# ScalarE evacuation of the three aggregation banks: one "closed" bank copied out and cleared, its offsets loaded ahead, and the per-tile offset table cut to four rows

A Trainium2 kernel in raw Bass, reviewed for correctness before it was run.

## The reference

~~~python
import numpy as np
import jax
import jax.numpy as jnp
def _softmax(x, axis=-1):
    return jax.nn.softmax(x, axis=axis)
def _gelu(x):
    return jax.nn.gelu(x, approximate=True)
def _silu(x):
    return jax.nn.silu(x)
def _sigmoid(x):
    return jax.nn.sigmoid(x)
def _layernorm(x, axis=-1, eps=1e-05):
    m = jnp.mean(x, axis=axis, keepdims=True)
    v = jnp.var(x, axis=axis, keepdims=True)
    return (x - m) / jnp.sqrt(v + eps)
def _scatter_add(tgt, idx, src, axis=0):
    return tgt.at[idx].add(src)
def _segment_sum(src, seg, n):
    return jax.ops.segment_sum(src, seg, n)
kernel_name = 'mk_gnn_ffn_d1_gnn_r8_3f4dca'
def setup_inputs(seed: int=0):
    np.random.seed(seed)
    _w = jnp.asarray
    def _rec_inputs():
        import jax
        import jax.numpy as jnp
        _gk = jax.random.key(seed)
        x = -0.0003713 + 1 * jax.random.normal(jax.random.fold_in(_gk, 1), (6250, 256), jnp.float32)
        src = jax.random.randint(jax.random.fold_in(_gk, 2), (100000,), 0, 6250, jnp.int32)
        dst = jnp.minimum((6250 * jax.random.uniform(jax.random.fold_in(_gk, 3), (100000,)) ** 2.0).astype(jnp.int32), 49999)
        _o = jnp.argsort(dst, stable=True)
        src = src[_o]
        dst = dst[_o]
        return (x, src, dst)
    x, src, dst = _rec_inputs()
    def _L0_gnn_setup():
        import jax, jax.numpy as jnp
        import numpy as np
        N = 6250
        E = 125000
        IN = 256
        H = 4
        D = 64
        OUT = 256
        key = jax.random.key(seed)
        k0, k1, k2, k3, k4 = jax.random.split(key, 5)
        x = jax.random.normal(k0, (N, IN), dtype=jnp.float32)
        edge_index = jax.random.randint(k1, (2, E), 0, N, dtype=jnp.int32)
        W = jax.random.normal(k2, (H, IN, D), dtype=jnp.float32) * 0.05
        attn = jax.random.normal(k3, (H, 2 * D), dtype=jnp.float32) * 0.05
        W_out = jax.random.normal(k4, (H * D, OUT), dtype=jnp.float32) * 0.05
        return {'x': x, 'edge_index': edge_index, 'W': W, 'attn': attn, 'W_out': W_out}
    _L0_gnn_all = _L0_gnn_setup()
    _L0_gnn_in = {k: v for k, v in _L0_gnn_all.items() if k in ('W', 'attn', 'W_out')}
    del _L0_gnn_all
    def _L0_ffn_setup():
        import jax, jax.numpy as jnp
        import numpy as np
        NUM_EXPERTS = 8
        TOP_K = 2
        B, S, D = (8, 1024, 256)
        def _moe(tokens, router_w, w1, b1, w2, b2):
            N = tokens.shape[0]
            E = router_w.shape[0]
            logits = tokens.astype(jnp.float32) @ router_w.astype(jnp.float32).T
            probs = jax.nn.softmax(logits, axis=-1)
            rw, re = jax.lax.top_k(probs, TOP_K)
            if TOP_K > 1:
                rw = rw / jnp.maximum(rw.sum(-1, keepdims=True), 1e-12)
            rw = rw.astype(tokens.dtype)
            combine = jnp.zeros((N, E), tokens.dtype).at[jnp.arange(N)[:, None], re].set(rw)
            out = tokens
            for e in range(E):
                h = jax.nn.gelu(tokens @ w1[e] + b1[e], approximate=False)
                y = h @ w2[e] + b2[e]
                out = out + combine[:, e:e + 1] * y
            return out
        key = jax.random.key(seed)
        ks = jax.random.split(key, 4)
        scale = 1.0 / np.sqrt(D).astype(np.float32)
        return {'input_embeddings': jax.random.normal(ks[0], (B, S, D), jnp.float32), 'router_w': jax.random.normal(ks[1], (NUM_EXPERTS, D), jnp.float32) * scale, 'w1': jax.random.normal(ks[2], (NUM_EXPERTS, D, D), jnp.float32) * scale, 'b1': jnp.zeros((NUM_EXPERTS, D), jnp.float32), 'w2': jax.random.normal(ks[3], (NUM_EXPERTS, D, D), jnp.float32) * scale, 'b2': jnp.zeros((NUM_EXPERTS, D), jnp.float32)}
    _L0_ffn_all = _L0_ffn_setup()
    _L0_ffn_in = {k: v for k, v in _L0_ffn_all.items() if k in ('router_w', 'w1', 'b1', 'w2', 'b2')}
    del _L0_ffn_all
    return {'x': x, 'src': src, 'dst': dst, 'L0_gnn_W': _L0_gnn_in['W'], 'L0_gnn_attn': _L0_gnn_in['attn'], 'L0_gnn_W_out': _L0_gnn_in['W_out'], 'L0_ffn_router_w': _L0_ffn_in['router_w'], 'L0_ffn_w1': _L0_ffn_in['w1'], 'L0_ffn_b1': _L0_ffn_in['b1'], 'L0_ffn_w2': _L0_ffn_in['w2'], 'L0_ffn_b2': _L0_ffn_in['b2']}
def reference(x, src, dst, L0_gnn_W, L0_gnn_attn, L0_gnn_W_out, L0_ffn_router_w, L0_ffn_w1, L0_ffn_b1, L0_ffn_w2, L0_ffn_b2):
    import jax
    import jax.numpy as jnp
    def _L0_gnn_ref(x, edge_index, W, attn, W_out):
        import jax, jax.numpy as jnp
        import numpy as np
        N = 6250
        E = 125000
        IN = 256
        H = 4
        D = 64
        OUT = 256
        src, dst = (edge_index[0], edge_index[1])
        h = jnp.einsum('ni,hid->nhd', x, W)
        h_src = h[src]
        h_dst = h[dst]
        a_src, a_dst = (attn[:, :D], attn[:, D:])
        e = jnp.einsum('ehd,hd->eh', h_src, a_src) + jnp.einsum('ehd,hd->eh', h_dst, a_dst)
        e = jnp.where(e > 0, e, 0.2 * e)
        e_max = jax.ops.segment_max(e, dst, num_segments=N)
        e_stable = jnp.minimum(e - e_max[dst], 20.0)
        alpha = jnp.exp(e_stable)
        alpha_sum = jax.ops.segment_sum(alpha, dst, num_segments=N)
        alpha_norm = alpha / (alpha_sum[dst] + 1e-08)
        msg = alpha_norm[:, :, None] * h_src
        out_h = jax.ops.segment_sum(msg, dst, num_segments=N)
        return out_h.reshape(N, H * D) @ W_out
    def _L0_ffn_ref(input_embeddings, router_w, w1, b1, w2, b2):
        import jax, jax.numpy as jnp
        import numpy as np
        NUM_EXPERTS = 8
        TOP_K = 2
        B, S, D = (8, 1024, 256)
        def _moe(tokens, router_w, w1, b1, w2, b2):
            N = tokens.shape[0]
            E = router_w.shape[0]
            logits = tokens.astype(jnp.float32) @ router_w.astype(jnp.float32).T
            probs = jax.nn.softmax(logits, axis=-1)
            rw, re = jax.lax.top_k(probs, TOP_K)
            if TOP_K > 1:
                rw = rw / jnp.maximum(rw.sum(-1, keepdims=True), 1e-12)
            rw = rw.astype(tokens.dtype)
            combine = jnp.zeros((N, E), tokens.dtype).at[jnp.arange(N)[:, None], re].set(rw)
            out = tokens
            for e in range(E):
                h = jax.nn.gelu(tokens @ w1[e] + b1[e], approximate=False)
                y = h @ w2[e] + b2[e]
                out = out + combine[:, e:e + 1] * y
            return out
        b, s, d = input_embeddings.shape
        tokens = input_embeddings.reshape(b * s, d)
        return _moe(tokens, router_w, w1, b1, w2, b2).reshape(b, s, d)
    edge_index = jnp.stack([src, dst])
    x = x + _L0_gnn_ref(_layernorm(x, axis=-1), edge_index, L0_gnn_W, L0_gnn_attn, L0_gnn_W_out)
    x = x + _L0_ffn_ref(_layernorm(x, axis=-1)[None], L0_ffn_router_w, L0_ffn_w1, L0_ffn_b1, L0_ffn_w2, L0_ffn_b2)[0]
    return x
_drawn_inputs = setup_inputs
def setup_inputs(seed=0):
    import zlib
    import numpy as np
    out = dict(_drawn_inputs(seed))
    spreads = {'L0_ffn_b1': (0.0, 0.328), 'L0_ffn_b2': (0.0, 0.1)}
    factors = {}
    for name, (base, spread) in spreads.items():
        noise = np.random.default_rng([zlib.crc32(name.encode()), seed]).standard_normal(out[name].shape)
        drawn = base * np.exp(spread * noise) if base else spread * noise
        out[name] = jnp.asarray(drawn.astype(out[name].dtype))
    for name, factor in factors.items():
        out[name] = (out[name] * factor).astype(out[name].dtype)
    return out
~~~

## The kernel before

This version passed the check below.

Parts that the change does not touch are left out, as marked.

~~~python
from contextlib import ExitStack
import concourse.bass as bass
from concourse import mybir
F32 = mybir.dt.float32
F32R = mybir.dt.float32r
BF16 = mybir.dt.bfloat16
I32 = mybir.dt.int32
U32 = mybir.dt.uint32
ALU = mybir.AluOpType
ACT = mybir.ActivationFunctionType
AX = mybir.AxisListType.X
ENG = mybir.EngineType
P = 128
BIG = 1.0e30
EPS = 1e-5
Q = 125
BT = 16
def gnn_ffn_kernel(nc, x, src, dst, W, attn, W_out, rw, w1, b1, w2, b2, out):
    N, D = x.shape
    E = src.shape[0]
    H, _, DH = W.shape
    NE = rw.shape[0]
    KC = D // P
    HW = DH + 1
    ROW = H * HW
    WIDE = ROW + H
    NB = N // Q
    CH = 800
    NCH = E // CH
    assert NB * Q == N and NCH * CH == E and NCH <= P and NB <= P
    TILES = (E + (P - 1) * NB) // P
    NBAT = -(-max(TILES, (E + P * NB) // P) // BT)
    NTS = NBAT * BT
    G = -(-(NTS + 1) // P)
    GT = G * P
    QUADS = BT // 4
    RING = 3
    AB = 3
    ZW = BT * H
    OHQ = 4
    GB = 3
    GROUPS = -(-NB // GB)
    size = lambda g: min(GB, NB - g * GB)
    parts = lambda g: [range(0, 2)] + ([range(2, 3)] if size(g) == 3 else [])
    START = 8
    PER = 3 * BT
    most = (E + P * NB) // P
    def tiles_of(g):
        nb = min(NB, (g + 1) * GB)
        return NTS if nb == NB else most * nb // NB
    def internal(name, shape, dt=F32):
        return nc.dram_tensor(name, shape, dt, kind="Internal").ap()
    table = internal("table", (N, ROW))
    dstP = internal("dstP", (E + 131, 1), I32)
    srcP = internal("srcP", (E + P, 1), I32)
    flag_d = internal("flag_d", (GT, P + 1))
    relb_d = internal("relb_d", (GT, P), BF16)
    mask_d = internal("mask_d", (4, GT))
    tab_d = internal("tab_d", (5, GT), I32)
    with ExitStack() as ctx:
        def sb(name, shape, dt=F32):
            return ctx.enter_context(nc.sbuf_tensor(name, shape, dt))
        ident = sb("ident", [P, P])
        wout_sb = sb("wout_sb", [P, KC, D])
        w1h, w1l = (sb(n, [P, NE, KC, D], F32R) for n in ("w1h", "w1l"))
        w2_sb = sb("w2_sb", [P, NE, KC, D])
        b1_sb = sb("b1_sb", [P, NE, KC])
        b2_sb = sb("b2_sb", [NE, D])
# ... lines 69 to 82 left out
        with ExitStack() as st:
            def s1(name, shape, dt=F32):
                return st.enter_context(nc.sbuf_tensor(name, shape, dt))
            def sem(name):
                return st.enter_context(nc.semaphore("p_" + name))
            bank = [st.enter_context(nc.psum_tensor(f"bank{i}", [P, 512], F32)) for i in range(8)]
# ... lines 89 to 95 left out
            CUT = [0, 10, 22, 36, NB]
            NCK = len(CUT) - 1
            HB = 20
            RS = HB // 2
# ... lines 100 to 120 left out
            iota0, iota1, nR, cR, scP, pex, dev, eqR, tR, tN, wR, onesR = (
                s1(n, [P, NB]) for n in ("iota0", "iota1", "nR", "cR", "scP", "pex", "dev", "eqR", "tR", "tN", "wR", "onesR"))
            nI = s1("nI", [P, NB], I32)
            mx, r0, r0b, pr0 = (s1(n, [P, 1]) for n in ("mx", "r0", "r0b", "pr0"))
            rotF = s1("rotF", [P, GROUPS * 4])
            iotaG = s1("iotaG", [P, GROUPS * 4])
            rotB = s1("rotB", [P, GROUPS * 4])
            tauC = s1("tauC", [P, G])
            tauE = s1("tauE", [P, G])
            tau1 = s1("tau1", [P, G])
            le1, le2 = (s1(n, [P, G, NB]) for n in ("le1", "le2"))
            nle, inn, ew, lastT, firstT, e0, jj, jnext, bmod, blk, blkb = (s1(n, [P, G]) for n in ("nle", "inn", "ew", "lastT", "firstT", "e0", "jj", "jnext", "bmod", "blk", "blkb"))
            e0I = s1("e0I", [P, G], I32)
            jI = s1("jI", [P, G], I32)
            win = s1("win", [P, G, P + 2], I32)
            winF = s1("winF", [P, G, P + 2])
            srcW = s1("srcW", [P, G, P], I32)
            srcF = s1("srcF", [P, G, P])
            rel = s1("rel", [P, G, P])
            relb = s1("relb", [P, G, P], BF16)
            flg = s1("flg", [P, G, P + 1])
            drowI = srcW[0:NB].rearrange("p g e -> p (g e)")[:, 0:CH]
            drowF = rel[0:NB].rearrange("p g e -> p (g e)")[:, 0:CH]
            cont, single, contn = (s1(n, [P, G]) for n in ("cont", "single", "contn"))
            vals = s1("vals", [P, G, 9])
            rows = s1("rows", [9, GT])
            rowsI = s1("rowsI", [9, GT], I32)
            padI = s1("padI", [1, 3, P + 2], I32)
            (pads, setup, ident_ok, first_ld, pad_cp, ld_w, ld_a, ld_r, dv, d1, m1, ch_ok, drow_ld, d2, m2, e0_ok, dwin_ld,
             swin_ld, st_ok, sd_in, sd_out, rs_ok, w_ok, ws_ok, at_ok, wc_ok, warm_ok, bn_ok, tr, trc, pr, prc, dN_ok, relT, relTc, srcT, srcTc, valT, valTc, rwT,
             idx_st, sel_ok) = (sem(n) for n in (
                "pads setup ident_ok first_ld pad_cp ld_w ld_a ld_r dv d1 m1 ch_ok drow_ld d2 m2 e0_ok dwin_ld "
                "swin_ld st_ok sd_in sd_out rs_ok w_ok ws_ok at_ok wc_ok warm_ok bn_ok tr trc pr prc dN_ok relT relTc srcT srcTc valT valTc rwT "
                "idx_st sel_ok").split())
            ld_x = [sem(f"ld_x{c}") for c in range(NCK)]
            row_st = [sem(f"row_st{u}") for u in range(RS)]
# ... lines 157 to 159 left out
            SPLIT = 112
# ... lines 161 to 164 left out
            SRCAT, RELAT, ROOT = 40, 46, [7, 19, 27]
            with nc.Block() as block:
                @block.sync
                def _(sp):
# ... lines 169 to 178 left out
                    for m in range(NB // 2):
                        if m == NB // 2 - 1:
                            sp.wait_ge(st_ok, 2)
                            sp.dma_start(relb_d.rearrange("(g q) e -> q g e", q=P), relb[:, :, :]).then_inc(idx_st, 16)
                            sp.wait_ge(st_ok, 3)
                            sp.dma_start(flag_d.rearrange("(g q) e -> q g e", q=P), flg[:, :, :]).then_inc(idx_st, 16)
                        sp.wait_ge(prc, 2 * m + 2)
                        v = 2 * m % HB
                        for lo, hi in ((0, SPLIT), (SPLIT, Q)):
                            sp.dma_start(tv[lo:hi, 2 * m:2 * m + 2, :], hrow[lo:hi, v:v + 2, :]).then_inc(row_st[m % RS], 16)
                    sp.wait_ge(valTc, 2)
                    sp.dma_start(mask_d, rows[0:4, :]).then_inc(idx_st, 16)
                    sp.dma_start(tab_d, rowsI[4:9, :]).then_inc(idx_st, 16)
                    sp.wait_ge(idx_st, 64)
                    for u in range(RS):
                        sp.wait_ge(row_st[u], stores[u])
                @block.gpsimd
                def _(pool):
                    gp = nc.gpsimd
                    imp = dict(allow_small_or_imprecise_dtypes=True)
                    gp.memset(ident[:], 0.0).then_inc(ident_ok, 1)
                    pool.wait_ge(ident_ok, 1)
# ... lines 201 to 212 left out
                    gp.memset(onesR[:], 1.0).then_inc(setup, 1)
                    gp.memset(offR[:, NB:NB + 1], float(E)).then_inc(setup, 1)
                    gp.memset(zc[:], 0.0).then_inc(setup, 1)
                    gp.memset(eps_sb[:], EPS).then_inc(setup, 1)
                    gp.memset(root_[:], -0.5).then_inc(setup, 1)
# ... lines 218 to 220 left out
                    pool.indirect_dma_start(out=drowI[:, :], out_offset=None, in_=dst.rearrange("(c e) -> c e", e=CH),
                                            in_offset=bass.IndirectOffsetOnAxis(ap=chI[:, 0:1], axis=0)).then_inc(drow_ld, 16)
                    pool.wait_ge(e0_ok, 1)
                    pool.wait_ge(pad_cp, 16 * 5)
                    for g in range(G):
                        pool.indirect_dma_start(out=win[:, g, :], out_offset=None, in_=dstP[:, :],
                                                in_offset=bass.IndirectOffsetOnAxis(ap=e0I[:, g:g + 1], axis=0)).then_inc(dwin_ld, 16)
                    for g in range(G):
                        pool.indirect_dma_start(out=srcW[:, g, :], out_offset=None, in_=srcP[:, :],
                                                in_offset=bass.IndirectOffsetOnAxis(ap=e0I[:, g:g + 1], axis=0)).then_inc(swin_ld, 16)
                @block.vector
                def _(dve):
# ... lines 233 to 249 left out
                    v.tensor_copy(selT[:, :].rearrange("p (k h) -> p k h", h=H),
                                  ident[0:H, 0:H].unsqueeze(1).to_broadcast([H, BT, H])).then_inc(sel_ok, 1)
                    dve.wait_ge(setup, 16)
                    dve.wait_ge(m1, 1)
# ... lines 254 to 337 left out
                    variance(3)
                    link(v.tensor_tensor(le2[:, :, :], tB(tN), cB(tau1), ALU.is_equal))
                    link(v.tensor_reduce(lastT[:, :], le2[:, :, :], AX, ALU.add))
                    link(v.tensor_tensor(le2[:, :, :], tB(tR), cB(tauC), ALU.is_equal))
                    link(v.tensor_reduce(firstT[:, :], le2[:, :, :], AX, ALU.add))
                    link(v.tensor_scalar(jj[:, :], nle[:, :], -1.0, None, ALU.add))
                    link(v.tensor_scalar(blk[:, :], jj[:, :], r0[:, 0:1], None, ALU.add))
                    link(v.tensor_scalar(blkb[:, :], blk[:, :], float(NB), -float(NB), ALU.is_ge, ALU.mult))
                    link(v.tensor_tensor(blk[:, :], blk[:, :], blkb[:, :], ALU.add))
                    link(v.tensor_tensor(jnext[:, :], jj[:, :], lastT[:, :], ALU.add))
                    link(v.tensor_scalar(jnext[:, :], jnext[:, :], float(NB - 1), None, ALU.min))
                    for col, a, more in ((4, jj, 0.0), (5, jnext, 1.0), (8, jj, 2.0)):
                        link(v.tensor_scalar(bmod[:, :], a[:, :], more, None, ALU.add))
                        link(v.tensor_scalar(blkb[:, :], bmod[:, :], 171.0, None, ALU.mult))
                        link(v.tensor_copy(jI[:, :], blkb[:, :]))
                        link(v.tensor_scalar(jI[:, :], jI[:, :], 9, None, ALU.arith_shift_right))
                        link(v.tensor_copy(blkb[:, :], jI[:, :]))
                        link(v.scalar_tensor_tensor(blkb[:, :], blkb[:, :], -3.0, bmod[:, :], ALU.mult, ALU.add))
                        link(v.tensor_scalar(vals[:, :, col], blkb[:, :], 512.0, None, ALU.mult))
                    link(v.tensor_scalar(vals[:, :, 6], blk[:, :], float(3 * H), None, ALU.mult))
                    link(v.scalar_tensor_tensor(blkb[:, :], jj[:, :], -float(NB), firstT[:, :], ALU.add, ALU.mult))
                    link(v.tensor_scalar(blkb[:, :], blkb[:, :], float(NB - 1), float(ROW), ALU.add, ALU.mult))
                    link(v.tensor_scalar(vals[:, :, 7], blkb[:, :], 0.0, None, ALU.max))
# ... lines 361 to 388 left out
                    link(v.tensor_tensor(contn[:, :], winF[:, :, P], winF[:, :, P + 1], ALU.is_equal))
                    link(v.tensor_tensor(contn[:, :], contn[:, :], lastT[:, :], ALU.is_gt))
                    link(v.tensor_tensor(contn[:, :], contn[:, :], single[:, :], ALU.mult))
                    link(v.tensor_tensor(single[:, :], single[:, :], cont[:, :], ALU.mult))
                    for k, a in enumerate((cont, single, contn)):
                        link(v.tensor_scalar(vals[:, :, k], a[:, :], BIG, -BIG, ALU.mult, ALU.add))
                    link(v.tensor_copy(vals[:, :, 3], rel[:, :, 0]))
                    dve.sem_inc(st_ok, 1)
                    two_banks((bank[6][:, 0:512], bank[7][:, 0:hi]), relE[:, 0:512], relE[:, 512:GT], relT, 1, relTc)
                    dve.wait_ge(valT, 1)
                    link(v.tensor_copy(rows[:, 0:512], bank[6][0:9, 0:512]))
                    link(v.tensor_copy(rows[:, 512:GT], bank[7][0:9, 0:hi]))
                    dve.sem_inc(valTc, 1)
                    link(v.tensor_copy(rowsI[:, :], rows[:, :]))
                    dve.sem_inc(valTc, 1)
                    dve.wait_ge(rwT, 1)
                    rT = bank[5][:, 256:256 + KC * NE].rearrange("p (k e) -> p k e", k=KC)
                    link(v.tensor_copy(rwh[:, :, :], rT))
                    link(v.tensor_tensor(rwl[:, :, :], rT, rwh[:, :, :], ALU.subtract))
                    dve.wait_ge(dN_ok, NB)
                    d3v = d3[0:Q, :].rearrange("p (b h s) -> p b h s", b=NB, s=3)
# ... lines 410 to 416 left out
                def _(pe):
                    T = nc.tensor
                    pe.wait_ge(ident_ok, 2)
                    pe.wait_ge(setup, 16)
                    pe.wait_ge(d1, 1)
                    T.matmul(bank[5][0:NB, 0:NCH], onesP[0:NCH, 0:NB], diag1[:, :], start=True, stop=True).then_inc(m1, 1)
                    def turn(b):
                        if b in CUT:
# ... lines 425 to 430 left out
                    def product(b):
# ... lines 432 to 437 left out
                        m.then_inc(pr, 1)
                    def turns(a, n, done):
                        for g in range(G):
                            t = T.transpose(bank[6 + g // 4][0:n, g % 4 * P:(g % 4 + 1) * P], a[:, g, :], ident[:])
                        t.then_inc(done, 1)
                    pe.wait_ge(ld_a, 16)
                    T.matmul(bank[7][:, 0:H * 2 * DH], onesP[0:1, :], att1[:, :], start=True, stop=True).then_inc(at_ok, 1)
                    turn(0)
                    turn(1)
# ... lines 447 to 452 left out
                    for b in range(NB):
# ... lines 454 to 456 left out
                        if b == 3:
                            pe.wait_ge(d2, 1)
                            T.matmul(bank[5][:, 128:128 + NB], onesP[0:NB, :], diag2[:, :], start=True, stop=True).then_inc(m2, 1)
                        if b == SRCAT:
                            pe.wait_ge(st_ok, 1)
                            turns(srcF, P, srcT)
                        if b == RELAT:
                            pe.wait_ge(st_ok, 2)
                            pe.wait_ge(srcTc, 2)
                            turns(rel, P, relT)
                        if b == NB - 1:
                            pe.wait_ge(st_ok, 4)
                            pe.wait_ge(relTc, 2)
                            turns(vals, 9, valT)
                            pe.wait_ge(ld_r, 16)
                            for k in range(KC):
                                t = T.transpose(bank[5][:, 256 + k * NE:256 + (k + 1) * NE], rwr[:, k * P:(k + 1) * P], ident[0:NE, 0:NE])
                            t.then_inc(rwT, 1)
                @block.scalar
                def _(act):
                    A = nc.scalar
                    act.dma_start(att1[:, :], attn.rearrange("(o h) d -> o (h d)", o=1)).then_inc(ld_a, 16)
                    for h in range(H):
                        act.dma_start(wraw[:, :, h, :], W[h].rearrange("(k p) d -> p k d", p=P)).then_inc(ld_w, 16)
                    act.dma_start(rwr[:, :], rw).then_inc(ld_r, 16)
                    act.wait_ge(setup, 16)
                    A.activation(warm[:, :], eps_sb[:, :], ACT.Sqrt, bias=zc[:, 0:1]).then_inc(warm_ok, 1)
                    act.wait_ge(ld_w, 16 * H)
                    for k in range(KC):
                        A.copy(wcat[:, k, 0:ROW].rearrange("p (h w) -> p h w", h=H)[:, :, 0:DH], wraw[:, k]).then_inc(wc_ok, 1)
                    def root(c):
                        b0, b1_ = CUT[c], CUT[c + 1]
                        act.wait_ge(sd_in, c + 1)
                        A.activation(sd[0:Q, b0:b1_], var[0:Q, b0:b1_], ACT.Sqrt, bias=eps_sb[0:Q, 0:1]).then_inc(sd_out, 1)
                    def copy_t(b):
                        act.wait_ge(tr, b + 1)
                        if b >= 2:
                            act.wait_ge(pr, b - 1)
                        A.copy(xnT[:, b % 2].rearrange("p k n -> p (k n)"), bank[b % 2][:, 0:KC * Q]).then_inc(trc, 1)
                    def copy_h(b):
                        act.wait_ge(pr, b + 1)
# ... lines 498 to 500 left out
                        if b in CUT:
                            act.wait_ge(rs_ok, CUT.index(b) + 1)
                        A.mul(hrow[0:Q, b % HB, :], bank[2 + b % 3][0:Q, 0:ROW], rstd[0:Q, b:b + 1]).then_inc(prc, 1)
                        A.mul(dN[0:Q, b, :], bank[2 + b % 3][0:Q, ROW:WIDE], rstd[0:Q, b:b + 1]).then_inc(dN_ok, 1)
                    copy_t(0)
                    for b in range(NB):
# ... lines 507 to 513 left out
        with ExitStack() as st:
            def s2(name, shape, dt=F32):
                return st.enter_context(nc.sbuf_tensor(name, shape, dt))
            def sem(name):
                return st.enter_context(nc.semaphore("e_" + name))
            agg_ps = st.enter_context(nc.psum_tensor("agg_ps", [P, AB, 512], F32))
            aggf = agg_ps[:, :, :].rearrange("p b c -> p (b c)")
            kbank, hb0, hb1, ob0, ob1 = (st.enter_context(nc.psum_tensor(n, [P, 512], F32))
# ... lines 522 to 529 left out
            iota_ps = kbank[:, 320:320 + P]
            sc_ps = kbank[:, 480:480 + H]
            rings = [s2(f"ring{r}", [P, BT, ROW]) for r in range(RING)]
            gathered = [sem(f"gathered{r}") for r in range(RING)]
            ring4 = [a[:, :, :].rearrange("p k (h w) -> p k h w", h=H) for a in rings]
            oh = s2("oh", [P, OHQ, 4, P])
            OT = s2("OT", [P, BT * P], BF16)
            flags = s2("flags", [ZW, 2, P + 1])
            masks = s2("masks", [H, 2, 4, BT + 1])
            tabs = s2("tabs", [1, 3, 5, BT], I32)
            dsum, eC, arg = (s2(n, [P, ZW]) for n in ("dsum", "eC", "arg"))
            FR = s2("FR", [ZW, 2 * P])
            Xm = s2("Xm", [ZW, 2, BT])
            EX = s2("EX", [H, 2, 2, BT + 1])
            CC = s2("CC", [H, 2, BT])
            tt_ = s2("tt_", [H, 1])
            DG = s2("DG", [H, H])
            ohF = s2("ohF", [H, P])
            CB = s2("CB", [ZW, 2])
# ... lines 549 to 556 left out
            EVEN = GB * Q + GB * Q % 2
# ... lines 558 to 577 left out
            S = {n: sem(n) for n in (
# ... lines 579 to 587 left out
            WHY = "worked out on the chip from a block number that is at most NB - 1"
            def loads(eng, ap, top_):
                return nc.values_load_multi_w_load_instructions(ap, engines=[eng], min_val=0, max_val=top_,
                                                                skip_runtime_bounds_check_because=WHY)[1]
            FETCHED = 16 * 4
            fetched = lambda b: FETCHED * (b // RING + 1)
            HC = lambda g, e, f: 2 * NE * g + 2 * e + f + 1
            YC = lambda g, e, i: NE * GB * g + size(g) * e + i + 1
            TC = lambda g, part: 2 * g + part + 1
            NC_ = lambda g: GB * g + size(g)
            bytes_of = lambda g: 16 * (GB * (g // 2) + size(g))
            LAST = START + 3 * GROUPS
            def place(it):
                return ((it - START) // 3, (it - START) % 3 * BT) if it >= START - 3 else (None, 0)
            with nc.Block() as block:
                @block.sync
                def _(sp):
                    def fetch(b):
# ... lines 606 to 611 left out
                        if b >= 3:
                            sp.wait_ge(S["agg"], BT * (b - 2))
                            sp.wait_ge(S["ev"], BT * (b - 2) - 1)
                            if b > 3:
                                sp.wait_ge(S["rs"], b - 3)
                        sp.dma_start(OT[:, :], relb_d[t0:t0 + BT, :].rearrange("t e -> (t e)").partition_broadcast(P)).then_inc(fld[r], 16)
                        sp.dma_start(flags[:, b % 2, :], flag_d[t0:t0 + BT, :].unsqueeze(1).to_broadcast([BT, H, P + 1])).then_inc(fld[r], 16)
                        sp.dma_start(masks[:, b % 2], mask_d[:, t0:t0 + BT + 1].partition_broadcast(H)).then_inc(fld[r], 16)
                        sp.dma_start(tabs[0:1, b % 3], tab_d[:, t0:t0 + BT].unsqueeze(0)).then_inc(fld[r], 16)
                    def load_x(g):
                        u = g % 2
# ... lines 623 to 625 left out
                        for i in range(size(g)):
                            sp.dma_start(y[0:Q, u, i, :], x[bass.ds(rows_[i], Q), :]).then_inc(x_ld[u], 16)
                    def store_y(g):
                        u = g % 2
                        sp.wait_ge(S["ya"], YC(g, NE - 1, size(g) - 1))
                        rows_ = loads(ENG.SP, rotI[0:1, g, :], (NB - 1) * Q)
                        for i in range(size(g)):
                            sp.dma_start(out[bass.ds(rows_[i], Q), :], y[0:Q, u, i, :]).then_inc(y_st[u], 16)
                    fetch(0)
                    for it in range(-1, LAST):
# ... lines 636 to 653 left out
                    for u in range(2):
                        sp.wait_ge(y_st[u], bytes_of(GROUPS - 1 if (GROUPS - 1) % 2 == u else GROUPS - 2))
                @block.gpsimd
                def _(pool):
                    gp = nc.gpsimd
                    def gathers(b, q):
                        if b >= RING:
                            pool.wait_ge(S["agg"], BT * (b - RING) + 4 * q + 4)
                        for k in range(4 * q, 4 * q + 4):
                            t = b * BT + k
                            pool.indirect_dma_start(out=rings[b % RING][:, k, :], out_offset=None, in_=table[:, :],
                                                    in_offset=bass.IndirectOffsetOnAxis(ap=srcE[:, t:t + 1], axis=0)).then_inc(gathered[b % RING], 16)
                    def deviations(g):
                        n = size(g)
                        pool.wait_ge(S["va"], g + 1)
                        if g > 0:
                            pool.wait_ge(S["xk"], NC_(g - 1))
                        gp.tensor_tensor(rstd[0:Q, 0:n], mv[0:Q, 0:n, 1], root_[0:Q, 0:1].to_broadcast([Q, n]), ALU.pow).then_inc(S["sq"], 1)
                    for it in range(-RING, LAST):
                        for q in range(QUADS):
# ... lines 674 to 680 left out
                def _(dve):
# ... lines 682 to 692 left out
                    def transposed_onehot(b):
                        dve.wait_ge(fld[b % RING], fetched(b))
                        v.tensor_scalar(OT[:, :], OT[:, :], pid[:, 0:1], None, ALU.is_equal).then_inc(S["otc"], 1)
                    def onehot(b, q):
# ... lines 697 to 700 left out
                        v.tensor_tensor(oh[:, (4 * b + q) % OHQ], iota_ps.unsqueeze(1).to_broadcast([P, 4, P]),
                                        relE[:, t0:t0 + 4].unsqueeze(2).to_broadcast([P, 4, P]), ALU.is_equal).then_inc(S["oh"], 1)
                    def front(b):
                        dve.wait_ge(S["D"], b + 1)
                        link(v.tensor_reduce(dsum[:, :], D_ps.rearrange("p (c s) -> p c s", s=3), AX, ALU.add))
                        dve.wait_ge(gathered[b % RING], 16 * BT * (b // RING + 1))
                        zv = dsum[:, :].rearrange("p (k h) -> p k h", h=H)
                        link(v.tensor_tensor(zv, ring4[b % RING][:, :, :, DH], zv, ALU.add))
# ... lines 709 to 743 left out
                    def rescale(b):
                        dve.wait_ge(S["sc"], b + 1)
                        dve.wait_ge(S["agg"], BT * b)
                        dve.wait_ge(S["zr"], BT * b - 1)
                        a = aggf[:, bass.ds(first["at"], ROW)].rearrange("p (h w) -> p h w", h=H)
                        v.tensor_tensor(a, a, sc[:, :].unsqueeze(2).to_broadcast([P, H, HW]), ALU.mult).then_inc(S["rs"], 1)
                    def message(b, q):
                        if q == 0:
                            dve.wait_ge(S["al"], 2 * (b + 1))
                        m = ring4[b % RING][:, 4 * q:4 * q + 4, :, 0:DH]
                        al = alpha_ps[:, 4 * H * q:4 * H * (q + 1)].rearrange("p (k h) -> p k h", h=H).unsqueeze(3)
                        v.tensor_tensor(m, m, al.to_broadcast([P, 4, H, DH]), ALU.mult).then_inc(S["msg"], 1)
                    def edges(it, k):
                        b = it + 1
# ... lines 758 to 786 left out
                    def divide(g):
                        n, j0 = size(g), g * GB
                        dve.wait_ge(S["ev"], tiles_of(g))
                        link(v.tensor_scalar(den[0:Q, 0:n, :], acc4[0:Q, j0:j0 + n, :, DH], 1e-8, None, ALU.add))
                        link(v.reciprocal(rden[0:Q, 0:n, :], den[0:Q, 0:n, :]))
                        if g > 0:
                            dve.wait_ge(S["tu"], TC(g - 1, 1))
                        v.tensor_tensor(xn[0:Q, 0:n, :].rearrange("p b (h w) -> p b h w", h=H), acc4[0:Q, j0:j0 + n, :, 0:DH],
                                        rden[0:Q, 0:n, :].unsqueeze(3).to_broadcast([Q, n, H, DH]), ALU.mult).then_inc(S["on"], 1)
                    def residual(g, part):
                        u, blocks = g % 2, parts(g)[part]
# ... lines 798 to 838 left out
                    def differences(g):
# ... lines 840 to 842 left out
                        link(v.tensor_tensor(dif[0:Q, 0:n, 0:NE], lg[0:Q, 0:n, :], first.to_broadcast([Q, n, NE]), ALU.subtract))
                        v.tensor_tensor(dif[0:Q, 0:n, NE:NE + 2], top[0:Q, 0:n, 0:2], first.to_broadcast([Q, n, 2]), ALU.subtract).then_inc(S["dif"], 1)
                    def combine(g):
                        u, n = g % 2, size(g)
# ... lines 847 to 945 left out
                def _(pe):
                    T = nc.tensor
                    def d_of_edges(b, half):
                        if half == 0:
                            pe.wait_ge(fld[b % RING], fetched(b))
                            pe.wait_ge(S["otc"], b + 1)
                            if b > 0:
# ... lines 953 to 979 left out
                    def bank_of_tiles(b, h):
                        if h == 0:
                            pe.wait_ge(fld[b % RING], fetched(b))
                        half["at"] = loads(ENG.PE, tabs[0:1, b % 3, 0, 8 * h:8 * h + 8], (AB - 1) * 512)
                    def aggregate(b, k):
# ... lines 985 to 992 left out
                        elif t > 1:
                            pe.wait_ge(S["zr"], t - 1)
                        T.matmul(aggf[:, bass.ds(half["at"][k % 8], ROW)], oh[:, (4 * b + q) % OHQ, k % 4, :], rings[b % RING][:, k, :],
                                 start=False, stop=True, skip_group_check=True).then_inc(S["agg"], 1)
# ... lines 997 to 1026 left out
                    def output(g, e, i):
                        last = size(g) - 1
                        if i == 0:
                            pe.wait_ge(S["gl"], HC(g, e, 1))
                            if e > 0:
                                pe.wait_ge(S["ya"], YC(g, e - 1, 2 if last == 2 else 0))
                            elif g > 0:
                                pe.wait_ge(S["ya"], YC(g - 1, NE - 1, 2))
# ... lines 1035 to 1135 left out
                    for it in range(-1, LAST):
                        p, s0 = place(it)
                        for k in range(BT):
                            edges(it, k)
                            s = s0 + k
                            if p is not None and 0 <= p < GROUPS:
                                experts(p, s)
                            if p is not None and p + 1 < GROUPS:
                                if s // 6 == NE - 1 and s % 6 in (0, 2):
                                    hidden(p + 1, 0, s % 6 // 2)
                                prepare(p + 1, s)
                            ahead(it, k)
                @block.scalar
                def _(act):
                    A = nc.scalar
                    accf = acc[:, :, :].rearrange("p b c -> p (b c)")
                    half = {}
                    def evacuate(b, k):
                        t, h = b * BT + k, k // 8
                        if k == 0:
                            act.wait_ge(fld[b % RING], fetched(b))
                        if k % 8 == 0:
                            part = slice(8 * h, 8 * h + 8)
                            half["zero"] = loads(ENG.Activation, tabs[0:1, b % 3, 1, part], (AB - 1) * 512)
                            half["from"] = loads(ENG.Activation, tabs[0:1, b % 3, 4, part], (AB - 1) * 512)
                            half["to"] = loads(ENG.Activation, tabs[0:1, b % 3, 3, part], (NB - 1) * ROW)
                        if t == 0:
                            act.wait_ge(S["am"], 1)
                        else:
                            act.wait_ge(S["agg"], t)
                            if t > 1:
                                act.wait_ge(S["ev"], t - 1)
                            A.copy(accf[:, bass.ds(half["to"][k % 8], ROW)], aggf[:, bass.ds(half["from"][k % 8], ROW)]).then_inc(S["ev"], 1)
                            act.wait_ge(S["ev"], t)
                            act.wait_ge(S["zr"], t)
                        A.copy(aggf[:, bass.ds(half["zero"][k % 8], ROW)], zc[:, 0:1].to_broadcast([P, ROW])).then_inc(S["zr"], 1)
                    def evacuate_last():
                        act.wait_ge(S["agg"], NTS)
                        act.wait_ge(S["ev"], NTS - 1)
                        A.copy(acc[:, NB - 1, :], agg_ps[:, (NB - 1) % AB, 0:ROW]).then_inc(S["ev"], 1)
                    GELUS = [s for s in range(3 * BT) if s % 6 in (0, 2)]
                    LATE = {26: 2, 42: 2, 44: 1}
                    def table_of_exp():
                        A.activation(warm2[:, :], zc[0:1, 0:1], ACT.Exp).then_inc(S["wm"], 1)
                    def weigh(b):
                        act.wait_ge(S["arg"], b + 1)
# ... lines 1182 to 1184 left out
                        A.activation(alpha_ps, arg[:, :], ACT.Exp).then_inc(S["al"], 1)
                        A.activation(ring4[b % RING][:, :, :, DH], arg[:, :].rearrange("p (k h) -> p k h", h=H), ACT.Exp).then_inc(S["al"], 1)
                        A.activation(sc[:, :], scA[:, :], ACT.Exp).then_inc(S["sc"], 1)
                    def gelu(g, e, f):
# ... lines 1189 to 1195 left out
                    def prepare(g, s):
                        u, n = g % 2, size(g)
                        if s == 11 or (s == 17 and n == 3):
# ... lines 1199 to 1203 left out
                            elif g > 0:
                                act.wait_ge(S["yb"], TC(g - 1, len(parts(g - 1)) - 1))
                            A.copy(oT[:, 0:len(blocks)].rearrange("p b k c -> p (b k c)"), ob1[:, 0:len(blocks) * KC * Q]).then_inc(S["oc"], 1)
                        elif s == 29 or (s == 31 and n == 3):
                            part = 0 if s == 29 else 1
# ... lines 1209 to 1219 left out
                    def high_w1(e):
                        act.wait_ge(ld_w1, 16)
                        A.copy(w1h[:, e, :, :], w1raw[:, e, :, :]).then_inc(S["w1c"], 1)
                    def weights(g):
                        act.wait_ge(S["ct"], g + 1)
                        act.wait_ge(S["pj"], TC(g, len(parts(g)) - 1))
                        A.copy(cT[:, 0:size(g) * Q], ob1[0:NE, 0:size(g) * Q]).then_inc(S["cc"], 1)
                    for it in range(-1, LAST):
                        p, s0 = place(it)
                        for k in range(BT):
# ... lines 1230 to 1233 left out
                            if it == 0 and k >= BT - NE:
                                high_w1(k - BT + NE)
                            elif it == NBAT and k == 0:
                                evacuate_last()
                            if k == 9 and it + 1 < NBAT and p is not None:
                                table_of_exp()
                            if k == 10 and it + 1 < NBAT:
                                weigh(it + 1)
                            if p is None:
                                continue
                            s = s0 + k
                            if p + 1 < GROUPS:
                                prepare(p + 1, s)
                            if s == 1 and 0 <= p < GROUPS:
                                weights(p)
                            for at in GELUS:
                                if at + LATE.get(at, 0) == s:
                                    e, f = at // 6 + 1, at % 6 // 2
                                    if e < NE and 0 <= p < GROUPS:
                                        gelu(p, e, f)
                                    elif e == NE and p + 1 < GROUPS:
                                        gelu(p + 1, 0, f)
_INS = ['x', 'src', 'dst', 'L0_gnn_W', 'L0_gnn_attn', 'L0_gnn_W_out', 'L0_ffn_router_w', 'L0_ffn_w1', 'L0_ffn_b1', 'L0_ffn_w2', 'L0_ffn_b2']
_OUTS = [((6250, 256), 'float32')]
def kernel(**inputs):
    import numpy as _np
    import concourse.bacc as _bacc
    from concourse import mybir as _mybir
    from concourse.bass_utils import run_bass_kernel_spmd as _run
    nc = _bacc.Bacc("TRN2", target_bir_lowering=False, num_devices=1)
    arrays, args = {}, []
    for name in _INS:
        a = _np.ascontiguousarray(inputs[name])
        arrays[f"in_{name}_dram"] = a
        args.append(nc.dram_tensor(f"in_{name}_dram", a.shape, _mybir.dt.from_np(a.dtype), kind="ExternalInput").ap())
    for i, (shape, dtype) in enumerate(_OUTS):
        dt = _mybir.dt.from_np(_np.dtype(dtype))
        args.append(nc.dram_tensor(f"out_{i}_dram", shape, dt, kind="ExternalOutput").ap())
# ... lines 1272 to 1276 left out
~~~

## The change

For each edge tile, ScalarE copies the finished block's PSUM bank to `acc` and clears a bank for later use. The new version clears the same bank it has just copied, so a single offset `(jj + 2) mod 3` replaces the separate "zero" and "from" offsets, and `tab_d`, `vals`, `rows` and `tabs` each lose a column or row. The register loads move out of `evacuate` into `addresses`, which fetches each half-batch's offsets a few steps early so that they no longer delay the evacuation chain.

~~~diff
--- before.py
+++ after.py
@@ -55,9 +55,9 @@
     srcP = internal("srcP", (E + P, 1), I32)
     flag_d = internal("flag_d", (GT, P + 1))
     relb_d = internal("relb_d", (GT, P), BF16)
     mask_d = internal("mask_d", (4, GT))
-    tab_d = internal("tab_d", (5, GT), I32)
+    tab_d = internal("tab_d", (4, GT), I32)
     with ExitStack() as ctx:
         def sb(name, shape, dt=F32):
             return ctx.enter_context(nc.sbuf_tensor(name, shape, dt))
         ident = sb("ident", [P, P])
@@ -128,9 +128,9 @@
             tauC = s1("tauC", [P, G])
             tauE = s1("tauE", [P, G])
             tau1 = s1("tau1", [P, G])
             le1, le2 = (s1(n, [P, G, NB]) for n in ("le1", "le2"))
-            nle, inn, ew, lastT, firstT, e0, jj, jnext, bmod, blk, blkb = (s1(n, [P, G]) for n in ("nle", "inn", "ew", "lastT", "firstT", "e0", "jj", "jnext", "bmod", "blk", "blkb"))
+            nle, inn, ew, lastT, firstT, e0, jj, bmod, blk, blkb = (s1(n, [P, G]) for n in ("nle", "inn", "ew", "lastT", "firstT", "e0", "jj", "bmod", "blk", "blkb"))
             e0I = s1("e0I", [P, G], I32)
             jI = s1("jI", [P, G], I32)
             win = s1("win", [P, G, P + 2], I32)
             winF = s1("winF", [P, G, P + 2])
@@ -141,11 +141,11 @@
             flg = s1("flg", [P, G, P + 1])
             drowI = srcW[0:NB].rearrange("p g e -> p (g e)")[:, 0:CH]
             drowF = rel[0:NB].rearrange("p g e -> p (g e)")[:, 0:CH]
             cont, single, contn = (s1(n, [P, G]) for n in ("cont", "single", "contn"))
-            vals = s1("vals", [P, G, 9])
-            rows = s1("rows", [9, GT])
-            rowsI = s1("rowsI", [9, GT], I32)
+            vals = s1("vals", [P, G, 8])
+            rows = s1("rows", [8, GT])
+            rowsI = s1("rowsI", [8, GT], I32)
             padI = s1("padI", [1, 3, P + 2], I32)
             (pads, setup, ident_ok, first_ld, pad_cp, ld_w, ld_a, ld_r, dv, d1, m1, ch_ok, drow_ld, d2, m2, e0_ok, dwin_ld,
              swin_ld, st_ok, sd_in, sd_out, rs_ok, w_ok, ws_ok, at_ok, wc_ok, warm_ok, bn_ok, tr, trc, pr, prc, dN_ok, relT, relTc, srcT, srcTc, valT, valTc, rwT,
              idx_st, sel_ok) = (sem(n) for n in (
@@ -187,9 +187,9 @@
                         for lo, hi in ((0, SPLIT), (SPLIT, Q)):
                             sp.dma_start(tv[lo:hi, 2 * m:2 * m + 2, :], hrow[lo:hi, v:v + 2, :]).then_inc(row_st[m % RS], 16)
                     sp.wait_ge(valTc, 2)
                     sp.dma_start(mask_d, rows[0:4, :]).then_inc(idx_st, 16)
-                    sp.dma_start(tab_d, rowsI[4:9, :]).then_inc(idx_st, 16)
+                    sp.dma_start(tab_d, rowsI[4:8, :]).then_inc(idx_st, 16)
                     sp.wait_ge(idx_st, 64)
                     for u in range(RS):
                         sp.wait_ge(row_st[u], stores[u])
                 @block.gpsimd
@@ -343,11 +343,9 @@
                     link(v.tensor_scalar(jj[:, :], nle[:, :], -1.0, None, ALU.add))
                     link(v.tensor_scalar(blk[:, :], jj[:, :], r0[:, 0:1], None, ALU.add))
                     link(v.tensor_scalar(blkb[:, :], blk[:, :], float(NB), -float(NB), ALU.is_ge, ALU.mult))
                     link(v.tensor_tensor(blk[:, :], blk[:, :], blkb[:, :], ALU.add))
-                    link(v.tensor_tensor(jnext[:, :], jj[:, :], lastT[:, :], ALU.add))
-                    link(v.tensor_scalar(jnext[:, :], jnext[:, :], float(NB - 1), None, ALU.min))
-                    for col, a, more in ((4, jj, 0.0), (5, jnext, 1.0), (8, jj, 2.0)):
+                    for col, a, more in ((4, jj, 0.0), (5, jj, 2.0)):
                         link(v.tensor_scalar(bmod[:, :], a[:, :], more, None, ALU.add))
                         link(v.tensor_scalar(blkb[:, :], bmod[:, :], 171.0, None, ALU.mult))
                         link(v.tensor_copy(jI[:, :], blkb[:, :]))
                         link(v.tensor_scalar(jI[:, :], jI[:, :], 9, None, ALU.arith_shift_right))
@@ -395,10 +393,10 @@
                     link(v.tensor_copy(vals[:, :, 3], rel[:, :, 0]))
                     dve.sem_inc(st_ok, 1)
                     two_banks((bank[6][:, 0:512], bank[7][:, 0:hi]), relE[:, 0:512], relE[:, 512:GT], relT, 1, relTc)
                     dve.wait_ge(valT, 1)
-                    link(v.tensor_copy(rows[:, 0:512], bank[6][0:9, 0:512]))
-                    link(v.tensor_copy(rows[:, 512:GT], bank[7][0:9, 0:hi]))
+                    link(v.tensor_copy(rows[:, 0:512], bank[6][0:8, 0:512]))
+                    link(v.tensor_copy(rows[:, 512:GT], bank[7][0:8, 0:hi]))
                     dve.sem_inc(valTc, 1)
                     link(v.tensor_copy(rowsI[:, :], rows[:, :]))
                     dve.sem_inc(valTc, 1)
                     dve.wait_ge(rwT, 1)
@@ -466,9 +464,9 @@
                             turns(rel, P, relT)
                         if b == NB - 1:
                             pe.wait_ge(st_ok, 4)
                             pe.wait_ge(relTc, 2)
-                            turns(vals, 9, valT)
+                            turns(vals, 8, valT)
                             pe.wait_ge(ld_r, 16)
                             for k in range(KC):
                                 t = T.transpose(bank[5][:, 256 + k * NE:256 + (k + 1) * NE], rwr[:, k * P:(k + 1) * P], ident[0:NE, 0:NE])
                             t.then_inc(rwT, 1)
@@ -535,9 +533,9 @@
             oh = s2("oh", [P, OHQ, 4, P])
             OT = s2("OT", [P, BT * P], BF16)
             flags = s2("flags", [ZW, 2, P + 1])
             masks = s2("masks", [H, 2, 4, BT + 1])
-            tabs = s2("tabs", [1, 3, 5, BT], I32)
+            tabs = s2("tabs", [1, 3, 4, BT], I32)
             dsum, eC, arg = (s2(n, [P, ZW]) for n in ("dsum", "eC", "arg"))
             FR = s2("FR", [ZW, 2 * P])
             Xm = s2("Xm", [ZW, 2, BT])
             EX = s2("EX", [H, 2, 2, BT + 1])
@@ -1148,28 +1146,33 @@
                 @block.scalar
                 def _(act):
                     A = nc.scalar
                     accf = acc[:, :, :].rearrange("p b c -> p (b c)")
-                    half = {}
+                    closed, row_of = {}, {}
+                    def addresses(it, k):
+                        b, h = (it, 1) if k < 8 else (it + 1, 0)
+                        if not 0 <= b < NBAT:
+                            return
+                        if k == 11:
+                            act.wait_ge(fld[b % RING], fetched(b))
+                        part = slice(8 * h, 8 * h + 8)
+                        if k in (5, 11):
+                            row_of[h] = loads(ENG.Activation, tabs[0:1, b % 3, 3, part], (NB - 1) * ROW)
+                        elif k in (7, 15):
+                            closed[h] = loads(ENG.Activation, tabs[0:1, b % 3, 1, part], (AB - 1) * 512)
                     def evacuate(b, k):
                         t, h = b * BT + k, k // 8
-                        if k == 0:
-                            act.wait_ge(fld[b % RING], fetched(b))
-                        if k % 8 == 0:
-                            part = slice(8 * h, 8 * h + 8)
-                            half["zero"] = loads(ENG.Activation, tabs[0:1, b % 3, 1, part], (AB - 1) * 512)
-                            half["from"] = loads(ENG.Activation, tabs[0:1, b % 3, 4, part], (AB - 1) * 512)
-                            half["to"] = loads(ENG.Activation, tabs[0:1, b % 3, 3, part], (NB - 1) * ROW)
+                        bank_ = aggf[:, bass.ds(closed[h][k % 8], ROW)]
                         if t == 0:
                             act.wait_ge(S["am"], 1)
                         else:
                             act.wait_ge(S["agg"], t)
                             if t > 1:
                                 act.wait_ge(S["ev"], t - 1)
-                            A.copy(accf[:, bass.ds(half["to"][k % 8], ROW)], aggf[:, bass.ds(half["from"][k % 8], ROW)]).then_inc(S["ev"], 1)
+                            act.wait_ge(S["zr"], t)
+                            A.copy(accf[:, bass.ds(row_of[h][k % 8], ROW)], bank_).then_inc(S["ev"], 1)
                             act.wait_ge(S["ev"], t)
-                            act.wait_ge(S["zr"], t)
-                        A.copy(aggf[:, bass.ds(half["zero"][k % 8], ROW)], zc[:, 0:1].to_broadcast([P, ROW])).then_inc(S["zr"], 1)
+                        A.copy(bank_, zc[:, 0:1].to_broadcast([P, ROW])).then_inc(S["zr"], 1)
                     def evacuate_last():
                         act.wait_ge(S["agg"], NTS)
                         act.wait_ge(S["ev"], NTS - 1)
                         A.copy(acc[:, NB - 1, :], agg_ps[:, (NB - 1) % AB, 0:ROW]).then_inc(S["ev"], 1)
@@ -1239,8 +1242,9 @@
                                 table_of_exp()
                             if k == 10 and it + 1 < NBAT:
                                 weigh(it + 1)
                             if p is None:
+                                addresses(it, k)
                                 continue
                             s = s0 + k
                             if p + 1 < GROUPS:
                                 prepare(p + 1, s)
@@ -1252,8 +1256,9 @@
                                     if e < NE and 0 <= p < GROUPS:
                                         gelu(p, e, f)
                                     elif e == NE and p + 1 < GROUPS:
                                         gelu(p + 1, 0, f)
+                            addresses(it, k)
 _INS = ['x', 'src', 'dst', 'L0_gnn_W', 'L0_gnn_attn', 'L0_gnn_W_out', 'L0_ffn_router_w', 'L0_ffn_w1', 'L0_ffn_b1', 'L0_ffn_w2', 'L0_ffn_b2']
 _OUTS = [((6250, 256), 'float32')]
 def kernel(**inputs):
     import numpy as _np
~~~

## The check

The check is the build for the chip, then a run in the instruction-level simulator with its race detector on. The run must end, and the outputs must be finite and agree with the reference within bounds. The ways it can end:

A. it passes
B. a data race: two accesses to the same memory (SBUF, PSUM or DRAM) that nothing orders, a PSUM bank conflict among them
C. a semaphore race: a wait that different increments can meet, or an increment or clear that is not ordered with a wait and can change what the wait sees
D. deadlock or hang: instructions wait on each other for ever, whether the build finds the cycle, the simulator stops, or the run times out
E. NaN or inf turns up in an output or on the way
F. wrong values: finite, but they differ from the reference by more than the check allows
G. a read of memory that was never written or still holds another tile's data, or an access out of bounds
H. the build refuses the kernel: no space, an operand or instruction that the hardware rules do not allow, or a check of the builder such as low-precision accumulation
I. the chip stops the program with an error

## The review, before the run

**Bank rotation.** Before, tile t cleared bank `(jnext+1)%3`. Now it copies and clears `(jj+2)%3`, the bank of block jj-1. During `evacuate(t)`, PE can be at tile t or t+1, because tile t+2 needs `zr >= t+1`. Those tiles use banks jj and, at most, jj+1 (mod 3), so the closed bank is disjoint. The copy waits for `agg >= t`, so every matmul of block jj-1 has landed.

**Cleared in time.** Block jj+1 reuses the bank of block jj-2, which is cleared on every tile of block jj-1. At least one tile of block jj lies between. The first tile t' of block jj+1 waits for `zr >= t'-1`, directly or through `rescale`, and that covers the last such clear. With this `dst` distribution each block has several tiles (about 8 in the smallest, about 110 in the largest), so no block is skipped.

**First use of bank 1: least trust.** During block 0 the closed bank is 2. Block 1's first tile closes bank 0. ScalarE therefore never clears bank 1 before block 1 accumulates into it with `start=False`; the old code did. This holds only if the write behind `S["am"]` covers bank 1 too, and that line is not shown.

Two shown facts point that way. ScalarE waits `S["am"] >= 1` at t = 0, where the old code wrote only bank 1, so a memset of bank 0 alone would not need the wait. The old t = 1 copy also read all 128 partitions of bank 2 before any ScalarE clear.

**Copy, then clear.** The copy waits for `ev >= t-1` and `zr >= t`. The clear of the same bank waits for `ev >= t`. Read-after-write, write-after-read and write-after-write are all ordered. On tiles that are not first in their block, zeros go to row NB-1, which `evacuate_last` overwrites after `ev >= NTS-1`. That final copy reads bank 49%3 = 1, while the tail tiles clear bank 51%3 = 0.

**`rescale`.** It writes the bank of tile 16b after `agg >= 16b` and `zr >= 16b-1`. ScalarE can then be in `evacuate(16b-1)` or `evacuate(16b)`. Their closed banks differ from that bank even when a block starts at 16b.

**Load schedule.** `row_of[1]` loads after step 5 and `closed[1]` after step 7, both for batch `it`. `row_of[0]` loads after step 11 and `closed[0]` after step 15, both for `it+1`. Each is ready before its first use at k = 8 or k = 0. Batch 0 is served at it = -1 through the `p is None` branch, which now calls `addresses` before `continue`. Batch 52 = NBAT returns early. Unused live values peak near 16, against 24 before, so register pressure falls.

**`tabs` waits.** The load at k = 11 waits for `fld[b % RING] >= fetched(b)`. `weigh(it+1)` at k = 10 already depends on that batch's fetched data through `arg`, so no new cycle appears. The k = 5 and k = 7 loads follow that wait in program order. `fetch(b+3)` reuses the slot only after `ev >= 16(b+1)-1`, after the last load and its use.

**Shapes.** Columns 0 to 7 of `vals` are all written. `turns(vals, 8, valT)`, `bank[6][0:8]`, `rowsI[4:8]`, `tab_d` (4, GT) and `tabs` [1, 3, 4, 16] agree. Rows 0, 2 and 3 keep their meaning. `idx_st` still reaches 64 from four DMAs.

**Arithmetic and bounds.** The largest input to the mod is 51, and 51·171 >> 9 = 17 is exact. The largest offset is 1024, and 1024 + 260 fits in 1536. The removed `jnext` has no remaining visible use; `lastT` still feeds `contn`.

**Written-bits.** A cleared bank gives the right sum whether the bit is set (add to zero) or clear (overwrite). The Trainium skill's PSUM page names 0 as the only seed safe either way.

Chances: A 86%, B 2%, C 1%, D 2%, E 2%, F 4%, G 1%, H 2%, I 0%.

Forecast: A

## The result

The version passed the check. It also gave the right result on a Trainium2 chip.

## An earlier try

An earlier version of this change failed with a data race:

~~~text
RaceCondition: Single-core race (core 0)
READ(agg_ps) without proper synchronization with prior op WRITE(agg_ps) which is Activation instruction #167, but this READ is only synchronized with Activation instructions through #165.
Prior Instruction I-30608 : ACT TensorCopy out=[dt.float32@agg_ps_set:R[Activation_tmp_30611][[1536, 128], [1, 260]]] in=[dt.float32@zc_set:[[1, 128], [0, 260]]]  update:S[e_zr]++1
Current Instruction I-30614 : ACT TensorCopy out=[dt.float32@acc_set:R[Activation_tmp_30621][[13000, 128], [1, 260]]] in=[dt.float32@agg_ps_set:R[Activation_tmp_30617][[1536, 128], [1, 260]]]  update:S[e_ev]++1
~~~

From that version to this one:

~~~diff
--- before.py
+++ after.py
@@ -1162,21 +1162,21 @@
                     def evacuate(b, k):
                         t, h = b * BT + k, k // 8
                         bank_ = aggf[:, bass.ds(closed[h][k % 8], ROW)]
                         if t == 0:
                             act.wait_ge(S["am"], 1)
                         else:
                             act.wait_ge(S["agg"], t)
                             if t > 1:
                                 act.wait_ge(S["ev"], t - 1)
+                            act.wait_ge(S["zr"], t)
                             A.copy(accf[:, bass.ds(row_of[h][k % 8], ROW)], bank_).then_inc(S["ev"], 1)
                             act.wait_ge(S["ev"], t)
-                            act.wait_ge(S["zr"], t)
                         A.copy(bank_, zc[:, 0:1].to_broadcast([P, ROW])).then_inc(S["zr"], 1)
                     def evacuate_last():
                         act.wait_ge(S["agg"], NTS)
                         act.wait_ge(S["ev"], NTS - 1)
                         A.copy(acc[:, NB - 1, :], agg_ps[:, (NB - 1) % AB, 0:ROW]).then_inc(S["ev"], 1)
                     GELUS = [s for s in range(3 * BT) if s % 6 in (0, 2)]
                     LATE = {26: 2, 42: 2, 44: 1}
                     def table_of_exp():
                         A.activation(warm2[:, :], zc[0:1, 0:1], ACT.Exp).then_inc(S["wm"], 1)
~~~

## Which parts matter

Each of these was run through the same check:

- the change without its part at lines 59 to 132 (from `tab_d = internal("tab_d", (5, GT), I32)`) of the kernel before: was refused by the build ("AssertionError: in_.size() = 3584, out.size() = 4480 in_.shape = (4, 896), out.shape = (5, 896) /   line 1277, in kernel: gnn_ffn_kernel(nc, *args) /   line 167, in gnn_ffn_kernel: @block.sync")
- the change without its part at lines 145 to 191 (from `vals = s1("vals", [P, G, 9])`) of the kernel before: was refused by the build ("AssertionError: in_.size() = 4480, out.size() = 3584 in_.shape = (5, 896), out.shape = (4, 896) /   line 1277, in kernel: gnn_ffn_kernel(nc, *args) /   line 167, in gnn_ffn_kernel: @block.sync")

## Why

**What changed.** The copies into `acc` keep their source bank, their destination and their tile numbers. Of these two operations, only the clear changed its bank. The old clear went to `(jnext + 1) mod 3`; the new one goes to the bank just copied, `(jj + 2) mod 3`.

**Clear of tile t-1, copy of tile t.** This pair is new. Inside one block both touch the same bank. In the old code, taking `lastT` as 1 on a block's last tile, the clear of tile t-1 never touched the bank that the copy of tile t reads.

The count is exact. Tile 0 clears without copying, so the clear of tile t-1 brings `S["zr"]` to t, and `act.wait_ge(S["zr"], t)` before the copy covers it.

The earlier try had that wait after the copy. Before the copy it knew at most three things:
- `agg >= t`, where tile t-1 on PE had waited only for `zr >= t-2`, by the printed `pe.wait_ge(S["zr"], t - 1)`;
- `ev >= t-1`, the copy before the clear in question;
- `zr >= t-1`, left over from the previous tile.

None of these covers the clear of tile t-1, and program order on ScalarE did not count as ordering. The detector reported such a pair: a clear that updates `e_zr`, then a copy that reads `agg_ps` and updates `e_ev`. Its message names no tile. Moving the one wait is the whole printed difference between the failing and the passing version.

By the code, that race fell on copies whose result is thrown away. Tiles that are not first in a block copy to row NB-1, which `evacuate_last` later overwrites. On a block's first tile the closed bank has changed, so the previous clear hit another bank. The output may therefore have been right in spite of the race; no value comparison for that try is shown.

**Copy, then clear.** `act.wait_ge(S["ev"], t)` stands between them. Without it no wait would order the clear after the copy, and on a block's first tile that copy carries the finished sum (not run).

**Reuse by PE.** Block jj+1 takes the bank of block jj-2, last cleared on the last tile of block jj-1. If block jj+1 starts at tile t', at least one tile of block jj lies between, so that clear belongs to tile t'-2 or earlier. `zr >= t'-1` covers it. A wait one lower would leave a block of a single tile uncovered (not run).

**Offsets.** `place(it)` gives `None` for it = -1 to 4, so batch 0 is served only by the `addresses(it, k)` call before `continue`. Without that call `closed[0]` would be missing at tile 0 (not run). Each load fills the half not in use: half 1 at k = 5 and 7, half 0 of the next batch at k = 11 and 15. With NBAT = 52 the guard stops loads past batch 51. `fetch(b+3)` waits for `ev >= 16(b+1)-1`, the copy of batch b's last tile, so the `tabs` slot is free by then.

**Shapes.** The two runs with a part left out were refused at the build, with (4, 896) against (5, 896) in one order or the other. They show that `tab_d` and the `rowsI` slice must shrink together, and nothing about ScalarE.

**Not settled.** Bank 1 is never cleared by ScalarE before block 1 accumulates into it. The line behind `S["am"]` is left out above; the right result on simulator and chip shows only that the bank's starting contents did no harm. No run isolates the load schedule, and no timing is shown.

## On a chip

This version also gave the right result on a Trainium2 chip, though one result does not cover every timing of the engines. The Trainium skill's PSUM page says that two engines on one bank and quadrant at once raise an error and can spoil data; by the code, the closed bank stays apart from the one PE accumulates into and the one `rescale` writes.

## The review in hindsight

The forecast of A was right. The deciding step is "The copy waits for `ev >= t-1` and `zr >= t`. The clear of the same bank waits for `ev >= t`." The earlier try lacked the `zr >= t` wait before the copy and failed there.

The weighting has a real flaw. The review gave least trust to the first use of bank 1, and closed the clear-then-copy pair in a few sentences without saying that this change creates it, or that the moved `zr` wait is what holds it. It also did not work out why t is the right count, namely that the clear of tile t-1 brings `zr` to t, while `agg >= t` and `ev >= t-1` reach no further than earlier instructions. The two diff lines that move the wait mark the place.

The bank 1 argument remains an inference from lines that are shown, and the result agrees with it.

## What to carry to other kernels

When two operations that used different buffers are changed to share one, list the pairs across consecutive trips as well as the pair inside a trip. Here the copy-then-clear order within a tile was waited for in both versions, and the clear of the previous tile against the next copy was the pair that failed. Two compute instructions on ScalarE still need a semaphore wait or an explicit drain between a write and a read of the same bytes: the detector refused ScalarE after ScalarE. Count the wait value out, since waits on neighbouring counters may stop one instruction short.
